# A change to a kernel

A Trainium2 kernel in raw Bass. Each change is traced through the code before it is run; then its result is given, and at the end why.

## The inputs

From the reference program:

~~~python
kernel_name = 'mk_decoder_preln_d4_seqx_r8_38d19d'
~~~

The reference program's inputs, by name, type and shape:

~~~text
x: float32 [32, 64, 256]
ctx_2048: float32 [32, 64, 256]
mask_Bx1xSxS_fk0: float32 [32, 1, 64, 64]
L0_attn_Wq: float32 [256, 256]
L0_attn_bq: float32 [256]
L0_attn_Wk: float32 [256, 256]
L0_attn_bk: float32 [256]
L0_attn_Wv: float32 [256, 256]
L0_attn_bv: float32 [256]
L0_attn_Wo: float32 [256, 256]
L0_attn_bo: float32 [256]
L0_xattn_w: float32 [256]
L0_xattn_u: float32 [256]
L0_ffn_w_gate: float32 [1024, 256]
L0_ffn_w_up: float32 [1024, 256]
L0_ffn_w_down: float32 [256, 1024]
L1_attn_wq: float32 [256, 256]
L1_attn_wk: float32 [256, 64]
L1_attn_wv: float32 [256, 64]
L1_attn_wo: float32 [256, 256]
L1_xattn_Wq: float32 [256, 256]
L1_xattn_Wg: float32 [256, 256]
L1_xattn_bg: float32 [256]
L1_xattn_Wkv: float32 [512, 256]
L1_xattn_Wo: float32 [256, 256]
L1_ffn_w1: float32 [704, 256]
L1_ffn_w2: float32 [704, 256]
L1_ffn_w3: float32 [256, 704]
L2_attn_Win: float32 [1024, 256]
L2_attn_Wconv: float32 [512, 1, 4]
L2_attn_bconv: float32 [512]
L2_attn_Wx: float32 [160, 512]
L2_attn_Wdt: float32 [512, 128]
L2_attn_bdt: float32 [512]
L2_attn_Wout: float32 [256, 512]
L2_attn_A_log: float32 [512, 16]
L2_attn_D: float32 [512]
L2_xattn_Wq: float32 [256, 256]
L2_xattn_Wk: float32 [256, 256]
L2_xattn_Wv: float32 [256, 256]
L2_xattn_Wo: float32 [256, 256]
L2_xattn_gate: float32 [1, 32, 1, 1]
L2_ffn_gate_W_packed: int32 [2048, 128]
L2_ffn_gate_scales: float32 [2048, 8]
L2_ffn_up_W_packed: int32 [2048, 128]
L2_ffn_up_scales: float32 [2048, 8]
L2_ffn_down_W_packed: int32 [256, 1024]
L2_ffn_down_scales: float32 [256, 64]
L3_attn_Wqkv: float32 [8192, 256]
L3_attn_Wz: float32 [4096, 256]
L3_attn_Wb: float32 [32, 256]
L3_attn_Wa: float32 [32, 256]
L3_attn_conv_w: float32 [8192, 4]
L3_attn_dt_bias: float32 [32]
L3_attn_A_log: float32 [32]
L3_attn_norm_w: float32 [128]
L3_attn_Wout: float32 [256, 4096]
L3_xattn_decay: float32 []
L3_xattn_W_in: float32 [256, 256]
L3_xattn_b_in: float32 [256]
L3_xattn_W_out: float32 [256, 256]
L3_xattn_b_out: float32 [256]
L3_xattn_gamma: float32 [256]
L3_xattn_beta: float32 [256]
L3_ffn_gate_w: float32 [256, 32]
L3_ffn_wg: float32 [32, 256, 96]
L3_ffn_wu: float32 [32, 256, 96]
L3_ffn_wd: float32 [32, 96, 256]
L3_ffn_sg: float32 [256, 192]
L3_ffn_su: float32 [256, 192]
L3_ffn_sd: float32 [192, 256]
~~~

## The kernel

This version passes the check below. Parts that the changes do not touch are left out, as marked.

~~~python
from contextlib import ExitStack
import numpy as np
import concourse.bass as bass
from concourse import mybir
F32 = mybir.dt.float32
BF16 = mybir.dt.bfloat16
I32 = mybir.dt.int32
ALU = mybir.AluOpType
ACT = mybir.ActivationFunctionType
AX = mybir.AxisListType
P = 128
B, S, D = 32, 64, 256
TOK = B * S
NT = TOK // P
BPT = P // S
DC = D // P
CH = 512
NCH = TOK // CH
TPC = CH // P
# ... lines 20 to 28 left out
def bcm(ap, n):
    return ap.unsqueeze(1).broadcast_to([ap.shape[0], n, ap.shape[1]])
# ... lines 31 to 33 left out
    def sb(self, name, shape, dt=F32):
        return self.ctx.enter_context(self.nc.sbuf_tensor(f"{self.tag}_{name}", shape, dt))
# ... lines 36 to 46 left out
    xv = x.rearrange("(t b) s d -> (b s) t d", b=BPT)
# ... lines 48 to 57 left out
def row_stats(g, dve, tiles):
    dve.drain()
    for t in g.known[-1] if g.known else []:
        dve.bn_aggr(g.mv[:, t, :], g.st[:, t, :])
    for t in tiles:
        dve.bn_stats(g.st[:, t, :], g.X[:, t, :])
    g.known.append(list(tiles))
# ... lines 65 to 182 left out
def attention(nc, g, tag, norm, w, hd, scale, rope=False, bias=False, mask_dram=None, gate=None):
    H = D // hd
# ... lines 185 to 197 left out
        wo = s.sb("wo", [P, DC, D])
# ... lines 199 to 236 left out
        po = s.ps("po", [P, 2, D])
# ... lines 238 to 244 left out
        heads = lambda t: t.rearrange("p r (h k) -> p r h k", k=S)
        rows = lambda t: t.rearrange("p (c s) -> p c s", s=S)
        taken = {}
        def take(eng, sem, n=1):
            count = taken.setdefault(id(eng), {})
            count[sem] = count.get(sem, 0) + n
            eng.wait_ge(sem, count[sem])
# ... lines 252 to 273 left out
                def first():
                    inputs(0, 0)
                    keys(0, 0)
                    keys(1, 0) if NP == 1 else keys(0, 1)
                    keys(0, 0) if NP == 1 else keys(1, 0)
# ... lines 279 to 294 left out
                def project(i, wt, chunks, src, done, bank):
                    for n, c in enumerate(chunks):
                        for kc in range(DC):
                            mm = pe.matmul(bank[:, n * P:(n + 1) * P], wt[:, kc, c * P:(c + 1) * P],
                                           src[:, kc, i * P:(i + 1) * P], start=kc == 0, stop=kc == DC - 1)
                    mm.then_inc(done, 1)
# ... lines 301 to 793 left out
        py = s.ps("py", [P, D])
# ... lines 795 to 885 left out
                def silu(t):
                    act.wait_ge(gate_ready, t + 1)
                    if t >= 2:
                        act.wait_ge(h_ready, t - 1)
                    act.activation(e[t % 2][:, :].rearrange("p (a b) -> p a b", a=2), pg[:, :, 0:HW], ACT.Silu,
                                   scale=gs[:, 0, t:t + 1]).then_inc(e_ready, 1)
# ... lines 892 to 934 left out
                def gate(t):
                    pe.wait_ge(xqT_ready, t + 1)
                    if t == 0:
                        pe.wait_ge(wq_ready, 1)
                    else:
                        pe.wait_ge(e_ready, t)
                    wide(t, pg, wq[0], gate_ready)
# ... lines 942 to 990 left out
        wq, wg, wo = [s.sb(n, [P, DC, D]) for n in ("wq", "wg", "wo")]
# ... lines 992 to 1014 left out
        py = s.ps("py", [P, 2, D])
# ... lines 1016 to 1070 left out
                def project(n, h):
                    if h == 0:
                        pe.wait_ge(o_ready, 2 * n + 2)
                    if 2 * n + h:
                        pe.wait_ge(y_added, 2 * n + h)
                    for k in range(2):
                        t0 = (2 * h + k) * P
                        for c in range(DC):
                            mm = pe.matmul(py[:, k, :], oT[n % 2][:, c, t0:t0 + P], wo[:, c, :], start=c == 0, stop=c == DC - 1)
                    mm.then_inc(y_ready, 1)
# ... lines 1081 to 1215 left out
def l2_attn(nc, g, a):
    DI, N, K, R = 512, 16, 4, 128
    IC = DI // P
# ... lines 1219 to 1237 left out
        zs = [s.sb(f"zs{k}", [P, IC, CH]) for k in range(2)]
# ... lines 1239 to 1254 left out
        py = s.ps("py", [P, 2, CH])
# ... lines 1256 to 1266 left out
        tap = lambda k, c: vec[:, k, c:c + 1]
# ... lines 1268 to 1556 left out
def l2_ffn(nc, g, a):
    H, BW, NW, NIT = 2048, 256, 3, 3
    NBLK = H // BW
    W1 = 2 * NW * BW
    with ExitStack() as ctx:
# ... lines 1562 to 1585 left out
        py = s.ps("py", [P, 2, DC, CH])
# ... lines 1587 to 1595 left out
        before = [sum(u < k for u in units) for k in range(len(items) + 1)]
        turns = [k - before[k] for k in range(len(items) + 1)]
        flat3 = lambda t: t.rearrange("p a b c -> p (a b c)")
        with nc.Block() as block:
# ... lines 1600 to 1605 left out
            def _(pe):
# ... lines 1607 to 1620 left out
                def turn(k):
                    _, h, i = items[k]
                    pe.wait_ge(yt_ready, 2 * h + i + 1)
                    for half, bank in ((0, pg), (1, pu)):
                        for j in range(2):
                            for oc in range(DC):
                                t0 = (2 * half + j) * P
# ... lines 1628 to 1642 left out
            def _(act):
# ... lines 1644 to 1653 left out
                for k, x in enumerate(items):
# ... lines 1655 to 1663 left out
                    else:
                        _, h, i = x
                        act.wait_ge(sum_done, before[k] - 2 * (1 - i))
                        act.activation(yT[i][:, :, :], py[:, i, :, :], ACT.Copy).then_inc(yt_ready, 1)
                act.preload_act_table_set("natural_log_exp_and_others")
            @block.vector
            def _(dve):
# ... lines 1671 to 1687 left out
                def scales(b):
                    dve.wait_ge(sign_ready, b + 1)
                    both = sgn[:, :, :, :].rearrange("p a b c -> p a (b c)")
                    dve.tensor_tensor(both, both, bcm(scl[b % 2][:, :, :].rearrange("p b c -> p (b c)"), 2), ALU.mult).then_inc(scaled, 1)
# ... lines 1692 to 1694 left out
                def inner(k):
                    q = k % 2
                    dve.wait_ge(sq_ready, before[k] + 1)
                    dve.tensor_scalar(sq[q][:, :], sq[q][:, :], 0.044715, 1.0, ALU.mult, ALU.add)
                    dve.drain()
                    dve.tensor_tensor(sq[q][:, :], sq[q][:, :], pg[:, q, :], ALU.mult).then_inc(z_ready, 1)
# ... lines 1701 to 1713 left out
                for k, x in enumerate(items):
# ... lines 1715 to 1727 left out
                    else:
                        _, h, i = x
                        dve.wait_ge(tt_ready, turns[k] + 1)
                        for half, bank in ((0, pg), (1, pu)):
                            t0 = (2 * h + i) * TPC + 2 * half
                            xv = g.X[:, t0:t0 + 2, :]
# ... lines 1734 to 1736 left out
def l3_attn(nc, g, a):
    NKH, K, H = 16, 4, 32
    NS = TPC * 2
    NL = 6
    HB = S // 2
    NSTEP = NKH * NCH
# ... lines 1743 to 1745 left out
    with ExitStack() as ctx:
# ... lines 1747 to 1751 left out
        small = s.sb("small", [P, NL, HB])
# ... lines 1753 to 1759 left out
        layer_norm(nc, g, "3a", early=early)
        gg = s.sb("gg", [P, NT, H])
# ... lines 1762 to 1768 stand in the diff
        BL = s.sb("BL", [P, NS, HB])
        BD = s.sb("BD", [P, NS, HB])
        PT = [s.sb(f"PT{k}", [P, NS, S]) for k in range(3)]
        vv = [s.sb(f"vv{k}", [P, NS, P]) for k in range(3)]
# ... lines 1773 to 1775 left out
        gm = [s.sb(f"gm{k}", [P, NS, S]) for k in range(2)]
        cum = nc.dram_tensor("dn_cum", [BPT, H, NCH, TPC, S], F32, kind="Internal").ap()
        ee = [s.sb(f"ee{k}", [P, NS, S]) for k in range(2)]
        zs = [s.sb(f"zs{k}", [P, 2, CH]) for k in range(4)]
# ... lines 1780 to 1786 stand in the diff
        sqr = s.sb("sqr", [P, P])
        osq = s.sb("osq", [P, NS, P])
        cn = s.sb("cn", [P, NS, P])
        cT = s.sb("cT", [P, NS, P])
        zz = [s.sb(f"zz{k}", [P, NS * HB]) for k in range(2)]
        Mt = s.sb("Mt", [P, NS, S])
        eb = s.sb("eb", [P, NS, S])
        kp_ = s.sb("kp", [P, NS, S])
        kd = s.sb("kd", [P, TPC, S])
        b0 = s.sb("b0", [P, NS, HB])
        rk = s.sb("rk", [P, TPC])
        cc = s.sb("cc", [P, NS])
        oss = s.sb("oss", [P, NS])
        fo = s.sb("fo", [P, NS])
        bA, bB, bC, bD = [s.ps(f"b{n}", [P, CH]) for n in "ABCD"]
        pm = s.ps("pm", [P, 2, CH])
        po = s.ps("po", [P, 2, CH])
# ... lines 1804 to 1817 stand in the diff
        slots = lambda t: t.rearrange("p (n t) -> p n t", t=S)
        heads = lambda t: t.rearrange("p a (n d) -> p (a n) d", d=P)
        pairs = lambda t: t[:, :, :].rearrange("p (j h) t -> p j h t", h=2)
        two = lambda t: t[:, :].rearrange("p (j h) -> p j h", h=2)
        byhead = lambda t: t.rearrange("p (h j) -> p h j", h=2)
# ... lines 1823 to 1825 left out
        halves = lambda t: t.rearrange("p (n t) -> p n t", t=HB)
        ab = osq[:, :, :].rearrange("p a b -> p (a b)").rearrange("p (t h) -> p t h", t=NT)
        sp_ = sqq[:, :].rearrange("p (t h) -> p t h", t=NT)
        taken = {}
        def take(eng, sem, n=1):
            count = taken.setdefault(id(eng), {})
# ... lines 1832 to 1850 stand in the diff
                    if b == 0:
                        take(sp, cb_free)
                    sp.dma_start(cb[u][b * S:(b + 1) * S, :, :, :, :].rearrange("p h q j t -> p h (q j t)"),
                                 cum[b:b + 1, kh * 2:kh * 2 + 2, :, :, :].rearrange("b h q j t -> b h (q j t)").broadcast_to([S, 2, NCH * CH // 2])).then_inc(cb_loaded[u], 16)
                def load_wo(kh):
                    u = kh % 2
                    take(sp, wo_free)
                    sp.dma_start(flat(wo[u][:, :, :]), a["dn_w"][kh, :, WALL:WALL + 2 * D]).then_inc(wo_loaded[u], 16)
# ... lines 1859 to 1873 left out
                for i in range(NSTEP):
                    sp.wait_ge(g_ready, i + 1)
                    kh, q = i // NCH + 1, i % NCH
                    if q < 2 and 2 <= kh < NKH:
# ... lines 1878 to 1884 stand in the diff
                pe.wait_ge(c_loaded, nl)
                for t in range(NT):
                    for kc in range(DC):
                        mm = pe.matmul(po[:, t // 8, (t % 8) * 2 * H:(t % 8 + 1) * 2 * H], g.XT[:, kc, t * P:(t + 1) * P],
                                       wab[:, kc, :], start=kc == 0, stop=kc == DC - 1)
                mm.then_inc(ab_ready, 1)
                def running():
                    take(pe, gg_ready)
                    for q in range(NCH):
                        mm = pe.matmul(pm[:, 0, q * P:(q + 1) * P], gg[:, q * TPC:(q + 1) * TPC, :].rearrange("p j h -> p (j h)"), lt[:, :],
                                       start=True, stop=True)
                    mm.then_inc(cum_ready, 1)
                    pe.matmul(pm[:, 1, :], lt[:, :], gg[:, :, :].rearrange("p t h -> p (t h)"), start=True, stop=True).then_inc(cum_ready, 1)
                def project(i, gi, bank):
                    wp = w[i // NCH % 2][:, 0:WC].rearrange("p (c n) -> p c n", c=DC)
                    q = i % NCH
                    for kc in range(DC):
                        mm = pe.matmul(bank[:, :], wp[:, kc, gi * P:(gi + 1) * P], g.XT[:, kc, q * CH:(q + 1) * CH],
                                       start=kc == 0, stop=kc == DC - 1)
# ... lines 1904 to 1910 stand in the diff
                            mm = pe.matmul(bank[:, j * D:(j + 1) * D], g.XT[:, kc, t0:t0 + P], wz[:, kc, :],
                                           start=kc == 0, stop=kc == DC - 1)
                    mm.then_inc(zp_ready, 1)
                def values(h, bank):
                    for j in range(TPC):
                        mm = pe.transpose(bank[:, j * P:(j + 1) * P], cv[:, 2 + h, j * P:(j + 1) * P], g.ident[:, :])
                    mm.then_inc(vt_ready, 1)
                def quarters(bank, left, right):
                    for n in range(NS):
                        for q in range(4):
                            r = slice(q * HB, (q + 1) * HB)
                            mm = pe.matmul(bank[r, n * HB:(n + 1) * HB], left(n, r), right(n, r), start=True,
# ... lines 1923 to 1929 stand in the diff
                    else:
                        take(pe, upd_ready)
                    if l == 2:
                        take(pe, mb_ready)
# ... lines 1934 to 1936 left out
                    else:
                        for n in range(NS):
                            for b in range(BPT):
                                up, low = slice(b * S, b * S + HB), slice(b * S + HB, (b + 1) * S)
                                mm = pe.matmul(pm[low, 0, n * HB:(n + 1) * HB], BT[m % 2][up, n, HB:S],
                                               x[up, 1, n * HB:(n + 1) * HB], start=True, stop=True,
# ... lines 1943 to 1949 stand in the diff
                        quarters(pm[:, 1, :], lambda n, r: x[r, 0, n * HB:(n + 1) * HB],
                                 lambda n, r: zt[r, n * HB:(n + 1) * HB]).then_inc(px_ready, 1)
                    else:
                        for n in range(NS):
                            for b in range(BPT):
                                low = slice(b * S + HB, (b + 1) * S)
                                mm = pe.matmul(pm[low, 1, n * HB:(n + 1) * HB], x[low, 0, n * HB:(n + 1) * HB],
                                               zt[low, n * HB:(n + 1) * HB], start=True, stop=True,
                                               tile_position=(b * S + HB, b * S + HB))
                        mm.then_inc(p5_ready, 1)
# ... lines 1960 to 1974 stand in the diff
                                for b in range(BPT):
                                    at = 1 - b if h else b
                                    mm = pe.matmul(po[rowsof(at), h, j * S:(j + 1) * S], XF[rowsof(b), 2 * j + h, :],
# ... lines 1978 to 1993 stand in the diff
                            for h in range(2):
                                for b in range(BPT):
                                    at = 1 - b if h else b
                                    mm = pe.matmul(po[rowsof(b), h, j * P:(j + 1) * P], Mt[rowsof(at), h * TPC + j, :],
# ... lines 1998 to 2081 stand in the diff
                act.wait_ge(c_loaded, nl)
                act.activation(rw[:, 1, :], rw[:, 1, :], ACT.Exp)
                take(act, ab_ready)
                act.activation(flat(ab), flat(po[:, :, :]), ACT.Copy)
# ... lines 2086 to 2090 left out
                act.activation(sp_, sp_, ACT.Ln, bias=g.ones[:, 0:1]).then_inc(pre_ready, 1)
                def tap(i, gi, bank):
                    take(act, p_ready)
                    act.activation(acc[:, gi, :], bank[:, :], ACT.Copy,
                                   scale=w[i // NCH % 2][:, OT + gi * K + K - 1:OT + gi * K + K]).then_inc(tap_ready, 1)
                def silu(gi):
                    take(act, conv_ready)
                    act.activation(cv[:, gi, :], acc[:, gi, :], ACT.Silu).then_inc(silu_ready, 1)
                def silu_turned(gi):
                    take(act, conv_ready)
                    src = acc[:, gi, :].rearrange("p (j b t) -> p j b t", b=BPT, t=S)
                    dst = cv[:, gi, :].rearrange("p (j b t) -> p j b t", b=BPT, t=S)
                    for b in range(BPT):
                        last = act.activation(dst[:, :, 1 - b, :], src[:, :, b, :], ACT.Silu)
                    last.then_inc(silu_ready, 1)
                def copy_z(zt, sign=1.0):
                    take(act, z_ready)
# ... lines 2108 to 2114 stand in the diff
                    take(act, p5_ready)
                    act.drain()
                    for b in range(BPT):
                        low = slice(b * S + HB, (b + 1) * S)
                        last = act.activation(XF[low, :, 0:HB], halves(pm[low, 1, 0:NS * HB]), ACT.Copy)
                    last.then_inc(xf_ready, 1)
                def gate(i, half, bank):
                    take(act, zp_ready)
                    act.activation(zs[i % 4][:, half, :], bank[:, :], ACT.Silu).then_inc(zs_done, 1)
                def decays(i):
                    take(act, gm_ready)
                    act.activation(ee[i % 2][:, :, :], gm[i % 2][:, :, :], ACT.Exp).then_inc(ee_ready, 1)
                def values(i, h, bank):
                    take(act, vt_ready)
                    act.activation(vv[i % 3][:, h::2, :], bank[:, :].rearrange("p (j d) -> p j d", d=P), ACT.Copy).then_inc(vv_done, 1)
                def running():
                    take(act, cum_ready)
                    act.activation(flat(csT[:, :, :]), pm[:, 0, :], ACT.Copy)
                    act.drain().then_inc(turned_done, 1)
                    take(act, cum_ready)
                    act.activation(flat(cs[:, :, :]), pm[:, 1, :], ACT.Copy)
                    act.drain().then_inc(cum_done, 1)
                def roots(i):
                    take(act, ssk_ready)
                    act.activation(lk[:, :], ssk[i % 2][:, :], ACT.Ln)
                    act.drain()
                    act.activation(sk[i % 3][:, 0, :], lk[:, :], ACT.Exp, scale=0.5)
# ... lines 2142 to 2204 stand in the diff
            @block.gpsimd
            def _(pool):
                pool.wait_ge(c_loaded, nl)
                take(pool, cum_done, 1)
                def decays(i):
                    kh, q = i // NCH, i % NCH
                    if q == 0:
                        take(pool, cb_loaded[i // NCH % 2], 16 * BPT)
                    for h in range(2):
                        own = cs[:, q * TPC:(q + 1) * TPC, kh * 2 + h:kh * 2 + h + 1].broadcast_to([P, TPC, S])
                        last = pool.tensor_tensor(gm[i % 2][:, h::2, :], cb[i // NCH % 2][:, h, q, :, :], own, ALU.subtract)
                    if q == NCH - 1:
                        last.then_inc(cb_free, 1)
                    pool.drain()
                    pool.tensor_scalar(gm[i % 2][:, :, :], gm[i % 2][:, :, :], 0.0, None, ALU.min).then_inc(gm_ready, 1)
                def step(i):
# ... lines 2221 to 2225 left out
                    if i % NCH == 2:
                        take(pool, wo_loaded[i // NCH % 2], 16)
                        pool.tensor_scalar(wo[i // NCH % 2][:, :, :], wo[i // NCH % 2][:, :, :], nw[:, 0:1], None, ALU.mult).then_inc(wo_ready, 1)
                    take(pool, c_ready)
                    pool.tensor_tensor(eb[:, :, :], ee[i % 2][:, :, :], bc(cc[:, :], S), ALU.mult).then_inc(eb_ready, 1)
                    pool.drain()
                    pool.tensor_tensor(kp_[:, :, :], eb[:, :, :], bcm(msk[:, 0, :], NS), ALU.mult).then_inc(kp_ready, 1)
                    take(pool, bt_ready)
                    pool.tensor_tensor(BL[:, :, :], BT[i % 2][:, :, 0:HB], first_half.unsqueeze(2).broadcast_to([P, NS, HB]), ALU.mult)
                    pool.tensor_tensor(BD[:, :, :], BT[i % 2][:, :, HB:S], second_half.unsqueeze(2).broadcast_to([P, NS, HB]), ALU.mult)
                    pool.drain()
                    pool.tensor_tensor(BD[:, :, :], BD[:, :, :], BL[:, :, :], ALU.add)
# ... lines 2238 to 2246 stand in the diff
                            last.then_inc(mb1_ready, 1)
                    last.then_inc(mb_ready, 1)
                decays(0)
# ... lines 2250 to 2252 left out
            def _(dve):
                dve.wait_ge(c_loaded, nl)
                dve.sem_inc(y_added, 1)
# ... lines 2256 to 2265 left out
                dve.scalar_tensor_tensor(gg[:, :, :], gg[:, :, :], -1.0, bcm(rw[:, 1, :], NT), ALU.mult, ALU.mult).then_inc(gg_ready, 1)
                def conv(i, gi, bank):
# ... lines 2268 to 2273 left out
                        if n < K - 1:
                            dve.drain()
# ... lines 2276 to 2282 stand in the diff
                        dve.drain().then_inc(diag_ready, 1)
                    else:
# ... lines 2285 to 2327 stand in the diff
                        dve.drain()
                        dve.tensor_reduce(rk[:, :], kd[:, :, :], AX.X, ALU.add)
                        dve.drain()
                        dve.tensor_scalar(ssk[i % 2][:, :], rk[:, :], 1e-6, None, ALU.add).then_inc(ssk_ready, 1)
                        dve.drain()
                        dve.reciprocal(rk[:, :], ssk[i % 2][:, :])
# ... lines 2334 to 2364 stand in the diff
        s = Scope(nc, g, ctx, "lk")
        wi = s.sb("wi", [P, DC, D])
        wo = s.sb("wo", [P, DC, D])
# ... lines 2368 to 2388 left out
        py = s.ps("py", [P, 2, TPC, D])
        (dexp, p_ready, xi_ready, scan_done, mr_ready, y_ready, y_done, stats_ready, rstd_ready, nm_ready, norm_ready, based,
         gained) = s.sem("dexp", "p_ready", "xi_ready", "scan_done", "mr_ready", "y_ready", "y_done", "stats_ready",
# ... lines 2392 to 2395 left out
        with nc.Block() as block:
            @block.tensor
            def _(pe):
# ... lines 2399 to 2407 left out
                def output(i):
# ... lines 2409 to 2415 left out
                    mm.then_inc(y_ready, 1)
# ... lines 2417 to 2457 left out
            def _(pool):
                pool.wait_ge(loaded, nl)
                def based_on(i):
                    pool.tensor_tensor(group(g.X, i), group(g.X, i), bcm(gb[:, 1, :], TPC), ALU.add).then_inc(based, 1)
# ... lines 2462 to 2558 left out
        py = s.ps("py", [P, TPC, CH])
# ... lines 2560 to 2648 left out
                def silu(m):
                    act.wait_ge(g_ready, m + 1)
                    if m >= 2:
                        act.wait_ge(hh_ready, m - 1)
                    act.activation(si[m % 2][:, :], pg[:, m % 2, :], ACT.Silu).then_inc(si_ready, 1)
# ... lines 2654 to 2723 left out
        g.X = s.sb("X", [P, NT, D])
# ... lines 2725 to 2729 left out
        g.ident = s.sb("ident", [P, P])
        g.ones = s.sb("ones", [P, P])
# ... lines 2732 to 2789 left out
    cv = i["L2_attn_Wconv"][:, 0, :]
# ... lines 2791 to 2796 left out
    wq, z, wo, cw = i["L3_attn_Wqkv"], i["L3_attn_Wz"], i["L3_attn_Wout"], i["L3_attn_conv_w"]
# ... lines 2798 to 2811 left out
    small = [p == t]
# ... lines 2813 to 2863 left out
~~~

## The check

Each version is built for the chip and then run in the instruction-level simulator with its race detector on. The run must end, and the outputs must be finite and agree with the reference within bounds. A version can fail by a data race, a semaphore race, a deadlock, NaN or inf, wrong values, a read of memory that it has not written, or a refusal by the build. The simulator fills memory that was never written with NaN and refuses most reads of bytes that still belong to an earlier tile.

## Change 1, to the kernel above

~~~diff
--- before.py
+++ after.py
@@ -1762,7 +1762,7 @@
         bt = s.sb("bt", [P, NT, H])
         w = [s.sb(f"w{k}", [P, WALL]) for k in range(2)]
         wo = [s.sb(f"wo{k}", [P, 2, D]) for k in range(2)]
-        XB = [s.sb(f"XB{k}", [P, 2, NS * HB]) for k in range(2)]
+        XB = [s.sb(f"XB{k}", [P, 2, NS * HB]) for k in range(3)]
         XF = s.sb("XF", [P, NS, S])
         mb = [s.sb(f"mb{k}", [P, NL - 2, NS * HB]) for k in range(2)]
         BT = [s.sb(f"BT{k}", [P, NS, S]) for k in range(2)]
@@ -1780,7 +1780,7 @@
         ssk = [s.sb(f"ssk{k}", [P, TPC]) for k in range(2)]
         lk = s.sb("lk", [P, TPC])
         sk = [s.sb(f"sk{k}", [P, 2, TPC]) for k in range(3)]
-        rb = [s.sb(f"rb{k}", [P, TPC]) for k in range(3)]
+        rb = [s.sb(f"rb{k}", [P, TPC]) for k in range(4)]
         xn = g.XN[:, :, :].rearrange("p a b -> p (a b)").rearrange("p (n t) -> p n t", t=CH)
         acc, cv = xn[:, 0:4, :], xn[:, 4:8, :]
         sqq = s.sb("sqq", [P, CH])
@@ -1804,14 +1804,14 @@
         (
             ab_ready, pre_ready, dn_ready, gg_ready, w0_loaded, w1_loaded, w_free, wo0_loaded, wo1_loaded, wo_free, wo_ready,
             p_ready, tap_ready, conv_ready, raw_free, silu_ready, zp_ready, zs_done, gm_ready, cum_ready, turned_done, cum_done, cum_stored, cb0_loaded, cb1_loaded, cb_free, ee_ready,
-            vt_ready, vv_done, g_ready, ssq_ready, sqr_ready, sst_ready, tq_done, ssk_ready, c_ready, eb_ready, kp_ready, bt_ready,
+            vt_ready, vv_done, g_ready, ssq_ready, sqr_ready, sst_ready, tq_done, ssk_ready, c_ready, eb_ready, kp_ready, bt_ready, pt_done,
             mb1_ready, mb_ready, turn_ready, xt_ready, xx_ready, z_ready, zz_ready, px_ready, upd_ready, diag_ready, p5_ready, xf_ready, sq_ready, mp_ready, mt_ready,
             o_ready, osq_ready, oss_ready, f_ready, cn_ready, ct_ready, cT_ready, y_ready, y_added
         ) = s.sem(
             "ab_ready", "pre_ready", "dn_ready", "gg_ready", "w0_loaded", "w1_loaded", "w_free", "wo0_loaded",
             "wo1_loaded", "wo_free", "wo_ready", "p_ready", "tap_ready", "conv_ready", "raw_free", "silu_ready", "zp_ready", "zs_done", "gm_ready",
             "cum_ready", "turned_done", "cum_done", "cum_stored", "cb0_loaded", "cb1_loaded", "cb_free", "ee_ready", "vt_ready", "vv_done", "g_ready", "ssq_ready", "sqr_ready", "sst_ready", "tq_done", "ssk_ready", "c_ready",
-            "eb_ready", "kp_ready", "bt_ready", "mb1_ready", "mb_ready", "turn_ready", "xt_ready", "xx_ready", "z_ready", "zz_ready",
+            "eb_ready", "kp_ready", "bt_ready", "pt_done", "mb1_ready", "mb_ready", "turn_ready", "xt_ready", "xx_ready", "z_ready", "zz_ready",
             "px_ready", "upd_ready", "diag_ready", "p5_ready", "xf_ready", "sq_ready", "mp_ready", "mt_ready", "o_ready", "osq_ready", "oss_ready", "f_ready",
             "cn_ready", "ct_ready", "cT_ready", "y_ready", "y_added")
         w_loaded, wo_loaded, cb_loaded = [w0_loaded, w1_loaded], [wo0_loaded, wo1_loaded], [cb0_loaded, cb1_loaded]
@@ -1832,19 +1832,19 @@
             count[sem] = count.get(sem, 0) + n
             eng.wait_ge(sem, count[sem])
         def schedule(step):
-            for i in range(NSTEP + 3):
+            for i in range(NSTEP + 4):
                 step(i)
         with nc.Block() as block:
             @block.sync
             def _(sp):
-                sp.sem_inc(w_free, 2)
+                sp.sem_inc(w_free, 4)
                 sp.sem_inc(wo_free, 2)
                 sp.sem_inc(cb_free, 2)
                 HW = WALL // 2
                 def load_w(kh, half):
                     u = kh % 2
                     if half == 0:
-                        take(sp, w_free)
+                        take(sp, w_free, 2)
                     sp.dma_start(w[u][:, half * HW:(half + 1) * HW], a["dn_w"][kh, :, half * HW:(half + 1) * HW]).then_inc(w_loaded[u], 16)
                 def load_cb(kh, b):
                     u = kh % 2
@@ -1878,7 +1878,7 @@
                         load_w(kh, q)
                     if q >= 2 and kh + 1 < NKH:
                         load_cb(kh + 1, q - 2)
-                    if q == 2 and 2 <= kh < NKH:
+                    if q == 3 and 2 <= kh < NKH:
                         load_wo(kh)
             @block.tensor
             def _(pe):
@@ -1904,7 +1904,6 @@
                     mm.then_inc(p_ready, 1)
                 def gate(i, half, bank):
                     wz = w[i // NCH % 2][:, OZ:OT].rearrange("p (c n) -> p c n", c=DC)
-                    take(pe, raw_free)
                     for j in range(2):
                         t0 = (i % NCH * TPC + half * 2 + j) * P
                         for kc in range(DC):
@@ -1923,7 +1922,7 @@
                                            stop=True, tile_position=(q * HB, q * HB))
                     return mm
                 def level_z(m, l):
-                    x, lv = XB[m % 2], mb[m % 2]
+                    x, lv = XB[m % 3], mb[m % 2]
                     if l == 1:
                         take(pe, mb1_ready)
                         take(pe, xx_ready)
@@ -1943,7 +1942,7 @@
                                                tile_position=(b * S, b * S + HB))
                     mm.then_inc(z_ready, 1)
                 def level_x(m, l, zt):
-                    x = XB[m % 2]
+                    x = XB[m % 3]
                     if l > 1:
                         take(pe, turn_ready)
                     if l < NL - 1:
@@ -1960,15 +1959,78 @@
                 def first(i):
                     if i % NCH == 0:
                         take(pe, w_loaded[i // NCH % 2], 32)
-                    project(i, 0, bA)
+                    project(i, 0, bD)
                 def step(i):
-                    new, mid, late, old = i < NSTEP, 0 < i <= NSTEP, 1 < i <= NSTEP + 1, i >= 3
-                    o = i - 3
+                    new, mid, late = i < NSTEP, 0 < i <= NSTEP, 1 < i <= NSTEP + 1
+                    old, ending = 2 < i <= NSTEP + 2, i > 3
+                    o, e = i - 3, i - 4
                     even, odd = zz[i % 2], zz[(i + 1) % 2]
                     if i == 0:
                         first(0)
+                    if late:
+                        take(pe, zz_ready)
                     if old:
                         take(pe, xf_ready)
+                    if mid:
+                        level_z(i - 1, 1)
+                    if late:
+                        level_x(i - 2, 3, even)
+                    if new:
+                        project(i, 1, bB)
+                        if i:
+                            take(pe, vv_done, 2)
+                        project(i, 2, bC)
+                    if i == 0:
+                        running()
+                    if ending:
+                        take(pe, cn_ready)
+                        for n in range(NS):
+                            mm = pe.transpose(po[:, n // 4, (n % 4) * P:(n % 4 + 1) * P], cn[:, n, :], g.ident[:, :])
+                        mm.then_inc(ct_ready, 1)
+                    if mid:
+                        take(pe, zz_ready)
+                    if late:
+                        level_z(i - 2, 4)
+                    if mid:
+                        level_x(i - 1, 1, odd)
+                    if ending:
+                        take(pe, cT_ready)
+                        if e % NCH == 0:
+                            take(pe, wo_ready)
+                        for j in range(TPC):
+                            for h in range(2):
+                                mm = pe.matmul(po[:, j // 2, (j % 2) * D:(j % 2 + 1) * D], cT[:, h * TPC + j, :],
+                                               wo[e // NCH % 2][:, h, :], start=h == 0, stop=h == 1)
+                        mm.then_inc(y_ready, 1)
+                    if late:
+                        take(pe, zz_ready)
+                    if mid:
+                        level_z(i - 1, 2)
+                    if late:
+                        level_x(i - 2, 4, even)
+                    if new:
+                        project(i, 3, bA)
+                        take(pe, raw_free)
+                        take(pe, silu_ready, 2)
+                        for j in range(TPC):
+                            for b in range(BPT):
+                                t0 = j * P + b * S
+                                mm = pe.matmul(bD[b * S:(b + 1) * S, j * P:(j + 1) * P], cv[:, 0, t0:t0 + S],
+                                               cv[:, 0:2, t0:t0 + S], start=True, stop=True, tile_position=(0, b * S))
+                        mm.then_inc(g_ready, 1)
+                        take(pe, raw_free, 2)
+                        take(pe, sq_ready)
+                        for j in range(TPC):
+                            mm = pe.matmul(bC[j * 32:(j + 1) * 32, 0:P], g.ones[:, 0:32], sqq[:, j * P:(j + 1) * P], start=True,
+                                           stop=True, tile_position=(0, j * 32))
+                        mm.then_inc(ssq_ready, 1)
+                    if mid:
+                        take(pe, zz_ready)
+                    if late:
+                        level_z(i - 2, 5)
+                    if mid:
+                        level_x(i - 1, 2, odd)
+                    if old:
                         take(pe, y_added)
                         for j in range(TPC):
                             for h in range(2):
@@ -1978,16 +2040,18 @@
                                                    PT[o % 3][rowsof(b), 2 * j + h, :], start=True, stop=True,
                                                    tile_position=(b * S, at * S))
                         mm.then_inc(mp_ready, 1)
+                    if new:
+                        take(pe, sqr_ready)
+                        pe.transpose(bC[:, P:2 * P], sqr[:, :], g.ident[:, :]).then_inc(sst_ready, 1)
+                        gate(i, 0, bB)
+                        take(pe, tq_done)
+                        gate(i, 1, bC)
                     if late:
                         take(pe, zz_ready)
                     if mid:
-                        level_z(i - 1, 1)
+                        level_z(i - 1, 3)
                     if late:
-                        level_x(i - 2, 3, even)
-                    if new:
-                        if i:
-                            take(pe, tq_done)
-                        project(i, 1, bB)
+                        level_x(i - 2, 5, even)
                     if old:
                         take(pe, mt_ready)
                         for j in range(TPC):
@@ -1998,84 +2062,16 @@
                                                    vv[o % 3][rowsof(at), 2 * j + h, :], start=True, stop=True,
                                                    tile_position=(at * S, b * S))
                         mm.then_inc(o_ready, 1)
-                    if mid:
-                        take(pe, zz_ready)
-                    if late:
-                        level_z(i - 2, 4)
-                    if mid:
-                        level_x(i - 1, 1, odd)
-                    if new:
-                        if i:
-                            take(pe, vv_done)
-                        project(i, 2, bC)
-                    if i == 0:
-                        running()
-                    if new:
-                        take(pe, raw_free)
-                        project(i, 3, bA)
-                    if late:
-                        take(pe, zz_ready)
-                    if mid:
-                        level_z(i - 1, 2)
-                    if late:
-                        level_x(i - 2, 4, even)
-                    if new:
-                        gate(i, 0, bB)
-                        take(pe, silu_ready, 2)
-                        for j in range(TPC):
-                            for b in range(BPT):
-                                t0 = j * P + b * S
-                                mm = pe.matmul(bD[b * S:(b + 1) * S, j * P:(j + 1) * P], cv[:, 0, t0:t0 + S],
-                                               cv[:, 0:2, t0:t0 + S], start=True, stop=True, tile_position=(0, b * S))
-                        mm.then_inc(g_ready, 1)
-                    if mid:
-                        take(pe, zz_ready)
-                    if late:
-                        level_z(i - 2, 5)
-                    if mid:
-                        level_x(i - 1, 2, odd)
-                    if new:
-                        gate(i, 1, bC)
-                    if old:
-                        take(pe, cn_ready)
-                        for n in range(NS):
-                            mm = pe.transpose(po[:, n // 4, (n % 4) * P:(n % 4 + 1) * P], cn[:, n, :], g.ident[:, :])
-                        mm.then_inc(ct_ready, 1)
+                    if i + 1 < NSTEP:
+                        take(pe, pt_done)
+                        first(i + 1)
                     if new:
                         take(pe, raw_free)
                         take(pe, silu_ready)
                         values(0, bA)
-                        take(pe, sq_ready)
-                        take(pe, zs_done)
-                        for j in range(TPC):
-                            mm = pe.matmul(bB[j * 32:(j + 1) * 32, 0:P], g.ones[:, 0:32], sqq[:, j * P:(j + 1) * P], start=True,
-                                           stop=True, tile_position=(0, j * 32))
-                        mm.then_inc(ssq_ready, 1)
-                    if late:
-                        take(pe, zz_ready)
-                    if mid:
-                        level_z(i - 1, 3)
-                    if late:
-                        level_x(i - 2, 5, even)
-                    if new:
                         take(pe, silu_ready)
-                        take(pe, zs_done)
+                        take(pe, zs_done, 2)
                         values(1, bC)
-                    if old:
-                        take(pe, cT_ready)
-                        if o % NCH == 0:
-                            take(pe, wo_ready)
-                        for j in range(TPC):
-                            for h in range(2):
-                                mm = pe.matmul(po[:, j // 2, (j % 2) * D:(j % 2 + 1) * D], cT[:, h * TPC + j, :],
-                                               wo[o // NCH % 2][:, h, :], start=h == 0, stop=h == 1)
-                        mm.then_inc(y_ready, 1)
-                    if new:
-                        take(pe, sqr_ready)
-                        pe.transpose(bB[:, P:2 * P], sqr[:, :], g.ident[:, :]).then_inc(sst_ready, 1)
-                    if i + 1 < NSTEP:
-                        take(pe, vv_done)
-                        first(i + 1)
                 schedule(step)
             @block.scalar
             def _(act):
@@ -2108,7 +2104,7 @@
                     act.activation(zt[:, :], pm[:, 0, 0:NS * HB], ACT.Copy, scale=sign).then_inc(zz_ready, 1)
                 def diagonal(m):
                     take(act, diag_ready)
-                    x = halves(XB[m % 2][:, 1, :])
+                    x = halves(XB[m % 3][:, 1, :])
                     act.activation(XF[:, :, 0:HB], x, ACT.Copy)
                     act.activation(XF[:, :, HB:S], x, ACT.Copy, scale=second_half)
                 def corner():
@@ -2142,63 +2138,69 @@
                     for b in range(BPT):
                         act.activation(sk[i % 3][rowsof(1 - b), 1, :], lk[rowsof(b), :], ACT.Exp, scale=0.5)
                 def step(i):
-                    new, mid, late, old = i < NSTEP, 0 < i <= NSTEP, 1 < i <= NSTEP + 1, i >= 3
+                    new, mid, late = i < NSTEP, 0 < i <= NSTEP, 1 < i <= NSTEP + 1
+                    old, ending = 2 < i <= NSTEP + 2, i > 3
                     even, odd = zz[i % 2], zz[(i + 1) % 2]
-                    if new:
-                        tap(i, 0, bA)
+                    if i == 0:
+                        tap(0, 0, bD)
                     if mid:
                         copy_z(odd)
                     if new:
                         tap(i, 1, bB)
+                        tap(i, 2, bC)
+                    if i == 0:
+                        running()
+                    if ending:
+                        take(act, ct_ready)
+                        act.activation(cT[:, :, :], heads(po[:, :, :]), ACT.Copy).then_inc(cT_ready, 1)
+                    if late:
+                        copy_z(even)
+                    if new:
+                        act.preload_act_table_set("silu_and_others")
+                        silu(0)
+                        silu(1)
+                        act.drain()
+                        act.activation(sqq[:, :], cv[:, 1, :], ACT.Square).then_inc(sq_ready, 1)
+                    if mid:
+                        copy_z(odd)
+                    if new:
+                        silu(2)
+                        tap(i, 3, bA)
+                        take(act, ssq_ready)
+                        act.activation(sqr[:, :], bC[:, 0:P], ACT.Copy).then_inc(sqr_ready, 1)
+                    if late:
+                        copy_z(even, -1.0)
+                        if old:
+                            take(act, mp_ready)
+                        diagonal(i - 2)
+                    if new:
+                        gate(i, 0, bB)
+                        gate(i, 1, bC)
+                        if i % NCH == NCH - 1:
+                            act.sem_inc(w_free, 1)
+                        silu_turned(3)
+                    if mid:
+                        copy_z(odd)
+                    if late:
+                        corner()
                     if old:
                         take(act, o_ready)
                         act.activation(osq[:, :, :], heads(po[:, :, :]), ACT.Square).then_inc(osq_ready, 1)
-                    if late:
-                        copy_z(even)
                     if new:
-                        tap(i, 2, bC)
+                        act.preload_act_table_set("natural_log_exp_and_others")
                     if i == 0:
-                        running()
+                        decays(0)
                     if old:
                         take(act, oss_ready)
                         act.activation(fo[:, :], fo[:, :], ACT.Ln)
                         act.drain()
                         act.activation(fo[:, :], fo[:, :], ACT.Exp, scale=-0.5).then_inc(f_ready, 1)
-                    if new:
-                        act.preload_act_table_set("silu_and_others")
-                        silu(0)
-                        silu(1)
-                        tap(i, 3, bA)
-                    if mid:
-                        copy_z(odd)
-                    if new:
-                        act.drain()
-                        act.activation(sqq[:, :], cv[:, 1, :], ACT.Square).then_inc(sq_ready, 1)
-                        gate(i, 0, bB)
-                        silu(2)
-                    if late:
-                        diagonal(i - 2)
-                        copy_z(even, -1.0)
-                    if new:
-                        gate(i, 1, bC)
-                    if old:
-                        take(act, ct_ready)
-                        act.activation(cT[:, :, :], heads(po[:, :, :]), ACT.Copy).then_inc(cT_ready, 1)
-                    if new:
-                        silu_turned(3)
-                        act.preload_act_table_set("natural_log_exp_and_others")
-                        take(act, ssq_ready)
-                        act.activation(sqr[:, :], bB[:, 0:P], ACT.Copy).then_inc(sqr_ready, 1)
-                    if mid:
-                        copy_z(odd)
-                    if late:
-                        corner()
+                    if i + 1 < NSTEP:
+                        tap(i + 1, 0, bD)
                     if new:
                         values(i, 0, bA)
                         values(i, 1, bC)
                         roots(i)
-                        if i == 0:
-                            decays(0)
                         if i + 1 < NSTEP:
                             decays(i + 1)
                 schedule(step)
@@ -2238,9 +2240,9 @@
                     pool.drain()
                     pool.tensor_tensor(b0[:, :, :], BD[:, :, :], bcm(small[:, 1, :], NS), ALU.mult)
                     pool.drain()
-                    if i >= 2:
+                    if i >= 3:
                         take(pool, xf_ready)
-                    pool.tensor_tensor(halves(XB[i % 2][:, 0, :]), b0[:, :, :], bcm(small[:, 0, :], NS), ALU.add).then_inc(xt_ready, 1)
+                    pool.tensor_tensor(halves(XB[i % 3][:, 0, :]), b0[:, :, :], bcm(small[:, 0, :], NS), ALU.add).then_inc(xt_ready, 1)
                     for l in range(1, NL - 1):
                         last = pool.tensor_tensor(halves(mb[i % 2][:, l - 1, :]), BD[:, :, :], bcm(small[:, 1 + l, :], NS), ALU.mult)
                         if l == 1:
@@ -2276,7 +2278,7 @@
                     last.then_inc(raw_free, 1)
                     dve.drain().then_inc(conv_ready, 1)
                 def update(m, l):
-                    x = XB[m % 2]
+                    x = XB[m % 3]
                     take(dve, px_ready)
                     dve.tensor_tensor(x[:, 1, :], x[:, 1, :], pm[:, 1, 0:NS * HB], ALU.add).then_inc(upd_ready, 1)
                     if l == NL - 2:
@@ -2285,43 +2287,42 @@
                         dve.drain()
                     dve.transpose(x[:, 0, :], x[:, 1, :]).then_inc(turn_ready, 1)
                 def step(i):
-                    new, mid, late, old = i < NSTEP, 0 < i <= NSTEP, 1 < i <= NSTEP + 1, i >= 3
-                    o = i - 3
+                    new, mid, late = i < NSTEP, 0 < i <= NSTEP, 1 < i <= NSTEP + 1
+                    old, ending = 2 < i <= NSTEP + 2, i > 3
+                    o, e = i - 3, i - 4
                     kh, q = i // NCH, i % NCH
-                    if old:
-                        take(dve, mp_ready)
-                        dve.tensor_tensor(Mt[:, :, :].rearrange("p (h j) t -> p h j t", h=2),
-                                          po[:, :, 0:TPC * S].rearrange("p h (j t) -> p h j t", t=S),
-                                          sk[o % 3][:, :, :].unsqueeze(3).broadcast_to([P, 2, TPC, S]), ALU.mult).then_inc(mt_ready, 1)
-                    if new:
-                        conv(i, 0, bA)
-                    if late:
-                        update(i - 2, 3)
-                    if new:
-                        conv(i, 1, bB)
-                    if mid:
-                        update(i - 1, 1)
-                    if old:
-                        take(dve, osq_ready)
-                        dve.tensor_reduce(oss[:, :], osq[:, :, :], AX.X, ALU.add)
-                        dve.drain()
-                        dve.scalar_tensor_tensor(byhead(fo[:, :]), byhead(oss[:, :]), 1.0 / P, bcm(rb[o % 3][:, :], 2), ALU.mult,
-                                                 ALU.add).then_inc(oss_ready, 1)
-                    if new:
-                        conv(i, 2, bC)
-                    if late:
-                        update(i - 2, 4)
-                    if old:
+                    if ending:
                         take(dve, f_ready)
                         for h in range(2):
                             for j in range(TPC):
                                 n = h * TPC + j
                                 last = dve.scalar_tensor_tensor(cn[:, n, :], heads(po[:, :, :])[:, n, :], fo[:, n:n + 1],
-                                                                heads(zs[o % 4][:, :, :])[:, 2 * j + h, :], ALU.mult, ALU.mult)
+                                                                heads(zs[e % 4][:, :, :])[:, 2 * j + h, :], ALU.mult, ALU.mult)
                         last.then_inc(cn_ready, 1)
+                    if late:
+                        update(i - 2, 3)
+                    if new:
+                        conv(i, 0, bD)
+                        conv(i, 1, bB)
+                    if mid:
+                        update(i - 1, 1)
+                    if new:
+                        conv(i, 2, bC)
+                    if ending:
+                        take(dve, y_ready)
+                        xv = g.X[:, e % NCH * TPC:(e % NCH + 1) * TPC, :]
+                        dve.tensor_tensor(xv, xv, po[:, :, :].rearrange("p a (n d) -> p (a n) d", d=D), ALU.add).then_inc(y_added, 1)
+                        if e // NCH == NKH - 1:
+                            row_stats(g, dve, range(e % NCH * TPC, (e % NCH + 1) * TPC))
+                        if e % NCH == NCH - 1:
+                            dve.sem_inc(wo_free, 1)
+                    if late:
+                        update(i - 2, 4)
                     if i == 0:
                         dve.reciprocal(bt[:, :, :], bt[:, :, :])
                     kq = bD[:, :].rearrange("p (j w t) -> p j w t", w=2, t=S)
+                    if i == 0:
+                        conv(i, 3, bA)
                     if new:
                         take(dve, g_ready)
                         dve.tensor_tensor(kd[:, :, :], kq[:, :, 0, :], bcm(ident64, TPC), ALU.mult)
@@ -2334,31 +2335,34 @@
                         dve.drain()
                         dve.tensor_tensor(two(cc), bt[:, q * TPC:(q + 1) * TPC, kh * 2:kh * 2 + 2], bc(rk[:, :], 2),
                                           ALU.mult).then_inc(c_ready, 1)
-                        conv(i, 3, bA)
                     if mid:
                         update(i - 1, 2)
+                    if old:
+                        take(dve, mp_ready)
+                        dve.tensor_tensor(Mt[:, :, :].rearrange("p (h j) t -> p h j t", h=2),
+                                          po[:, :, 0:TPC * S].rearrange("p h (j t) -> p h j t", t=S),
+                                          sk[o % 3][:, :, :].unsqueeze(3).broadcast_to([P, 2, TPC, S]), ALU.mult).then_inc(mt_ready, 1)
                     if new:
+                        take(dve, sst_ready)
+                        dve.tensor_scalar(rb[i % 4][:, :], bC[:, P:2 * P:32], 1e-6, 128e-6, ALU.add, ALU.mult).then_inc(tq_done, 1)
                         take(dve, eb_ready)
                         dve.tensor_tensor(pairs(BT[i % 2]), kq[:, :, 0, :].unsqueeze(2).broadcast_to([P, TPC, 2, S]), pairs(eb),
                                           ALU.mult).then_inc(bt_ready, 1)
+                        if i:
+                            conv(i, 3, bA)
+                        if q == NCH - 1:
+                            dve.sem_inc(w_free, 1)
                         take(dve, kp_ready)
                         dve.tensor_tensor(pairs(PT[i % 3]), kq[:, :, 1, :].unsqueeze(2).broadcast_to([P, TPC, 2, S]),
-                                          pairs(kp_), ALU.mult)
+                                          pairs(kp_), ALU.mult).then_inc(pt_done, 1)
                         take(dve, xt_ready)
-                        dve.transpose(XB[i % 2][:, 1, :], XB[i % 2][:, 0, :]).then_inc(xx_ready, 1)
+                        dve.transpose(XB[i % 3][:, 1, :], XB[i % 3][:, 0, :]).then_inc(xx_ready, 1)
                     if old:
-                        take(dve, y_ready)
-                        xv = g.X[:, o % NCH * TPC:(o % NCH + 1) * TPC, :]
-                        dve.tensor_tensor(xv, xv, po[:, :, :].rearrange("p a (n d) -> p (a n) d", d=D), ALU.add).then_inc(y_added, 1)
-                        if o // NCH == NKH - 1:
-                            row_stats(g, dve, range(o % NCH * TPC, (o % NCH + 1) * TPC))
-                        if o % NCH == NCH - 1:
-                            dve.sem_inc(wo_free, 1)
-                    if new:
-                        take(dve, sst_ready)
-                        dve.tensor_scalar(rb[i % 3][:, :], bB[:, P:2 * P:32], 1e-6, 128e-6, ALU.add, ALU.mult).then_inc(tq_done, 1)
-                        if q == NCH - 1:
-                            dve.sem_inc(w_free, 1)
+                        take(dve, osq_ready)
+                        dve.tensor_reduce(oss[:, :], osq[:, :, :], AX.X, ALU.add)
+                        dve.drain()
+                        dve.scalar_tensor_tensor(byhead(fo[:, :]), byhead(oss[:, :]), 1.0 / P, bcm(rb[o % 4][:, :], 2), ALU.mult,
+                                                 ALU.add).then_inc(oss_ready, 1)
                 schedule(step)
 def l3_xattn(nc, g, a):
     with ExitStack() as ctx:
~~~

### Trace

1. Hunks in order.
 - XB goes from 2 to 3 buffers and rb from 3 to 4. Semaphore `pt_done` is added.
 - The schedule runs `NSTEP + 4` trips. `w_free` starts at 4 and is taken by 2. `load_wo` moves to q == 3.
 - `gate` on PE loses `take(pe, raw_free)`. `level_z`, `level_x`, `diagonal`, `update` and the pool write use `XB[m % 3]`.
 - The PE step is reordered: projection 0 and Gram use bD, ssq/sst move to bC, and the y part lags by e = i-4.
 - ACT is reordered, with `tap(i + 1, 0, bD)` prefetched and `act.sem_inc(w_free, 1)` added.
 - Pool takes `xf_ready` from i >= 3. DVE is reordered: cn and y use e, conv 3 sits late, and `pt_done` is incremented on PT.

2. Trip bounds. NSTEP = 16·4 = 64, so i runs 0..67. `old` is 3..66 (o = 0..63), `ending` is 4..67 (e = 0..63), `late` is 2..65 and `mid` is 1..64. Every chunk gets each stage once.

3. bD. Can the Gram overwrite raw projection data? `take(pe, raw_free)` is conv 0's increment, and conv follows the tap. Then DVE reads kq for kd, BT and PT, and PT carries `pt_done`. PE takes `pt_done` before `first(i + 1)`. PT is the last kq reader, so bD is covered.

4. bB, bC, bA. In step i, project 1 writes bB. Its last reader, gate (i-1, 0), was covered by `take(pe, zs_done, 2)` at the end of step i-1. bC and bA wait for `take(pe, vv_done, 2)`. Before ssq into bC, `take(pe, raw_free, 2)` covers conv 1 and conv 2, which also frees bB for gate 0. Gate 1 into bC follows `sqr_ready` and `tq_done`, the ACT and DVE readers of bC. `values(0, bA)` takes the fourth `raw_free`. Takes per step: 1+2+1 = 4, matching four convs. The lost take in `gate` is thus replaced.

5. po. In step 4, DVE reads po for cn (after `f_ready`), PE transposes after `cn_ready`, ACT copies, and PE multiplies after `cT_ready`. DVE adds and raises `y_added` to 2, counting the initial 1. PE in step 3 took 1, and in step 4 takes 2 before the mp matmuls. o follows `mt_ready`, and osq, oss, f close the loop to the next cn. In step 67 only the ending part runs, with no po writer after it.

6. zz counts. Step 1 gives z(0,1), z(0,2), z(0,3): three increments and two PE takes. Step 2 takes the third at the start, then four more for z(1,1), z(0,4), z(1,2), z(0,5), leaving z(1,3). ACT copies run odd, even, odd, even negated, odd, the same order. In step 65 late runs without mid: takes for z(63,3), z(63,4), z(63,5). DVE's px order 3, 1, 4, 2 matches PE's. pm bank 1 is protected after level 5 by the `xf_ready` taken at the head of old steps.

7. XB, mb, BT. At i = 3 pool rewrites XB[0] after `xf_ready` 1, chunk 0's corner, which ACT writes after the diagonal copy and level 5. But mb and BT still have two buffers, and the pool wait is now one chunk weaker: can mb[i % 2] be overwritten under level_z(i-2, 4)? Pool writes mb after `bt_ready`. DVE raises that after `update(i - 2, 4)`, whose `px_ready` comes from a PE matmul behind level_z(i-2, 4). BT[i % 2] is read by level_z(i-2, 5). DVE writes it after `update(i - 1, 2)`, whose px follows that read on PE, and the Trainium skill's TensorE page states that matmuls complete in program order. Both hold.

8. XF. mp for chunk o reads XF in step i while ACT's `diagonal(i - 2)` rewrites it in the same step. `if old: take(act, mp_ready)` stands directly before the rewrite. Counts: steps 3..65 take 63 of 64 increments, always the current one.

9. Rings on SBUF. zs[i % 4] is read as zs[e % 4] with e = i-4, the same slot. ACT's gate(i) follows `take(act, ct_ready)` of step i, which follows cn. rb[o % 4] at step i reads slot (i-3) % 4 while step i wrote i % 4. PT[i % 3] is rewritten after DVE's `mp_ready` in that step; vv[i % 3] and sk[i % 3] after ACT's `o_ready`, itself after `mt_ready`. acc[:, 0] is rewritten by the prefetched tap after ACT's own silu(0), with `act.drain()` between them.

10. Deadlock at step 0. eb needs ee(0), and `decays(0)` now stands after `silu_turned(3)`, which needs conv 3. `if i == 0: conv(i, 3, bA)` runs before `g_ready`, so no cycle forms. ACT's gate 1 needs `tq_done`, which DVE raises before `eb_ready`. Then PT, `pt_done`, first(1) and tap(1, 0) follow.

11. Deadlock at a middle step. DVE's sst needs sqr, ACT's sqr needs ssq, and PE's ssq needs convs 0–2 and sq only. ACT's mp wait follows its copy of z(i-2, 5), which PE needs only later. PE's mp needs `y_added`, raised after `cT_ready` on an ACT line before that wait. ACT's oss wait depends on DVE's PT and xt, fed by pool with ee(i) from step i-1. No cycle.

12. w_free. Initial 4; loads take 2 and 4. Head 2 needs 6: ACT's and DVE's increments of step 3. Could two ACT increments meet it without DVE's? ACT's next is in step 7, behind conv results DVE issues after its step 3 increment; DVE's next is likewise behind ACT taps of steps 4 and later. So 6 means both. The PE gate reads ended at `zp_ready`, and DVE's conv ended in a drain. This is the riskiest semaphore: two engines share it, mutually unordered, yet the wait needs both.

13. wo. For head 2 SP at i = 7 needs `wo_free` 3, raised at e = 3, that is step 7. Pool scales it at i = 10 and PE first uses it at i = 12. SP's g_ready 8 does not depend on it.

14. Space and tables. XB adds 2 KiB and rb 16 bytes per partition. The printed buffers reach roughly 175 KiB against about 208 KiB usable. silu_and_others stays active through silu_turned; the Ln/Exp set is preloaded before decays and fo.

15. Weighing: no printed access is unordered and no count disagrees. The riskiest new access is the pool rewrite of mb[i % 2] under the weaker `xf_ready`, closed by `take(pool, bt_ready)` behind `update(i - 2, 4)`. A residual doubt is the shared `w_free`. The forecast is a pass.

Verdict before the run: it passes the check (chance of passing: 80 in 100).

### Result

The version passed the check. It also gave the right result on a Trainium2 chip.

## Why change 1 passed

A near version deadlocked:

~~~text
DeadlockException: Deadlock detected!
simulate(): machine quiescent with 23 timeline(s) still parked — deadlock:
  core 0 I-21686: parked on SemWait { wait: SyncWait { sync_type: semaphore, id: 221, ant_name: Some("dn_g_ready"), wait_mode: sem_ge_imm, wait_value: Some(2), wait_reg: None }, receive_overhead_ns: 0 }
  core 0 I-21937: parked on SemWait { wait: SyncWait { sync_type: semaphore, id: 211, ant_name: Some("dn_pt_done"), wait_mode: sem_ge_imm, wait_value: Some(1), wait_reg: None }, receive_overhead_ns: 29 }
[cut]
~~~

From that version to this one:

~~~diff
--- before.py
+++ after.py
@@ -2189,4 +2189,6 @@
                     if new:
                         act.preload_act_table_set("natural_log_exp_and_others")
+                    if i == 0:
+                        decays(0)
                     if old:
                         take(act, oss_ready)
@@ -2200,6 +2202,4 @@
                         values(i, 1, bC)
                         roots(i)
-                        if i == 0:
-                            decays(0)
                         if i + 1 < NSTEP:
                             decays(i + 1)
~~~

The easiest place to break is trip 0, where ACT gains `tap(i + 1, 0, bD)`, which waits for a projection of the next chunk. That projection is `first(i + 1)`, and PE issues it behind `take(pe, pt_done)`. DVE raises `pt_done` on PT, behind `take(dve, eb_ready)` and `take(dve, kp_ready)`. Pool makes eb and kp from `ee`, and for chunk 0 ACT produces `ee` in `decays(0)`. An engine queue runs in order, so `decays(0)` must stand ahead of that tap. The printed lines `if i == 0:` / `decays(0)` do so, and later chunks get theirs from `decays(i + 1)` one trip earlier.

The near version kept `decays(0)` after `roots(i)`, behind the tap. The ring is then ACT tap, PE `pt_done`, DVE `eb_ready`, Pool's need of `ee`, ACT again. Its message fits: `dn_pt_done` with wait value 1 is likely PE before `first(1)`, and `dn_g_ready` with 2 likely SP, whose `sp.wait_ge(g_ready, i + 1)` at i = 1 needs a Gram PE never reaches. The rule, that no engine may wait ahead of its own work that the wait depends on, comes from the code. The near version, which differs only in where `decays(0)` stands, bears it out; the message prints two of the parked waits, not the whole ring.

The trace in hindsight. The forecast was right. Step 10 decided it: it placed `decays(0)` for trip 0, then ran PT, `pt_done`, `first(1)` and `tap(1, 0)` in that order.

Step 11 is false in "PE's ssq needs convs 0–2 and sq only": PE also passes `take(pe, silu_ready, 2)` before the Gram, and earlier `zz_ready`, `cT_ready` and others on its queue. The absence of a cycle still stands.

Step 14's "roughly 175 KiB" rested on left-out lines, since shapes such as `WALL` are not printed. The build settles the space; the added 2 KiB and 16 bytes are right.

Step 15 ranked the `mb` rewrite as riskiest; the near version shows the trip 0 order was. The passing runs leave no fault in the shared `w_free`.

To carry over. When a change prefetches the next trip's work on an in-order engine behind a new semaphore, trace the first trip: whatever the signalling engine needs from that in-order engine, including one-time start-up work, must already be issued ahead of the prefetch's wait.
